# A change to a kernel

A Trainium2 kernel in Tile for eight cores. Each change is traced through the code before it is run; then its result is given, and at the end why.

## The inputs

From the reference program:

~~~python
kernel_name = 'mk_macaron_d1_jaxref_r8_beb9ea'
_drawn_inputs = setup_float32
def setup_float32(seed: int=0):
    np.random.seed(seed)
    _w = jnp.asarray
    def _L0_attn_setup():
        import jax, jax.numpy as jnp
        import numpy as np
        D_MODEL = 128
        N_HEAD = 16
        HEAD_DIM = D_MODEL // N_HEAD
        EPS = 1e-06
        B, T = (4, 128)
        def _eml(x, agg, eps=EPS):
            return jnp.log(jnp.abs(x) + eps) - jnp.log(agg + eps)
        def _split_heads(t):
            b, s, _ = t.shape
            return t.reshape(b, s, N_HEAD, HEAD_DIM).transpose(0, 2, 1, 3)
        key = jax.random.key(0)
        k0, k1, k2, k3 = jax.random.split(key, 4)
        x = jax.random.normal(k0, (B, T, D_MODEL), dtype=jnp.float32)
        bound = 0.1 / np.sqrt(D_MODEL)
        w_qkv = jax.random.uniform(k1, (3 * D_MODEL, D_MODEL), jnp.float32, -bound, bound)
        w_ky = jax.random.uniform(k2, (D_MODEL, D_MODEL), jnp.float32, -bound, bound)
        w_proj = jax.random.uniform(k3, (D_MODEL, D_MODEL), jnp.float32, -bound, bound)
        return {'x': x, 'w_qkv': w_qkv, 'w_ky': w_ky, 'w_proj': w_proj}
    _L0_attn_in = _L0_attn_setup()
    def _L0_ffn_setup():
        import jax, jax.numpy as jnp
        import numpy as np
        S, N, D, F, E = (256, 8, 128, 512, 8)
        STD = 0.02
        key = jax.random.key(0)
        ks = jax.random.split(key, 5)
        x = jax.random.normal(ks[0], (S, N, D), dtype=jnp.float32)
        Wg = jax.random.normal(ks[1], (E, D), dtype=jnp.float32) * STD
        W1 = jax.random.normal(ks[2], (E, F, D), dtype=jnp.float32) * STD
        b1 = jnp.zeros((E, F), dtype=jnp.float32)
        W2 = jax.random.normal(ks[3], (E, D, F), dtype=jnp.float32) * STD
        b2 = jnp.zeros((E, D), dtype=jnp.float32)
        return {'x': x, 'Wg': Wg, 'W1': W1, 'b1': b1, 'W2': W2, 'b2': b2}
    _L0_ffn_in = _L0_ffn_setup()
    _d = {'L0_attn_x': _L0_attn_in['x'], 'L0_attn_w_qkv': _L0_attn_in['w_qkv'], 'L0_attn_w_ky': _L0_attn_in['w_ky'], 'L0_attn_w_proj': _L0_attn_in['w_proj'], 'L0_ffn_Wg': _L0_ffn_in['Wg'], 'L0_ffn_W1': _L0_ffn_in['W1'], 'L0_ffn_b1': _L0_ffn_in['b1'], 'L0_ffn_W2': _L0_ffn_in['W2'], 'L0_ffn_b2': _L0_ffn_in['b2']}
    _x0 = _d['L0_attn_x']
    _d['L0_attn_x'] = jax.random.normal(jax.random.fold_in(jax.random.key(0), 1), (4, 512, 128), dtype=_x0.dtype)
    del _x0
    return _d
def setup_float32(seed=0):
    import zlib
    import numpy as np
    out = dict(_drawn_inputs(seed))
    spreads = {'L0_ffn_b1': (0.0, 0.8), 'L0_ffn_b2': (0.0, 0.457)}
    factors = {'L0_attn_w_qkv': 8.0,
     'L0_attn_w_ky': 8.0,
     'L0_attn_w_proj': 8.0,
     'L0_ffn_Wg': 2.965,
     'L0_ffn_W1': 5.925,
     'L0_ffn_W2': 5.367}
    for name, (base, spread) in spreads.items():
        noise = np.random.default_rng([zlib.crc32(name.encode()), seed]).standard_normal(out[name].shape)
        drawn = base * np.exp(spread * noise) if base else spread * noise
        out[name] = jnp.asarray(drawn.astype(out[name].dtype))
    for name, factor in factors.items():
        out[name] = (out[name] * factor).astype(out[name].dtype)
    return out
def setup_inputs():
    return {k: jnp.asarray(v).astype(jnp.bfloat16) for k, v in setup_float32(0).items()}
~~~

## The kernel

This version passes the check below. Parts that the changes do not touch are left out, as marked.

~~~python
import math
from concourse import mybir, bass
from concourse.libnrt import get_dma_mask_from_physical, logical_to_physical_core_id, PhysicalAddress
AF = mybir.ActivationFunctionType
ALU = mybir.AluOpType
AX = mybir.AxisListType
PSUM = bass.MemoryType.PSUM
BF = mybir.dt.bfloat16
F16 = mybir.dt.float16
F32 = mybir.dt.float32
I32 = mybir.dt.int32
U32 = mybir.dt.uint32
ET = mybir.EngineType
EPS = 1e-6
CM = 96
C1, C2 = 64, 72
def input_shard_spec():
    return {
        "L0_attn_x": (("core_a", "core_b"), "hbm", None),
        "L0_attn_w_ky": ("hbm", None),
        "L0_ffn_W1": (("core_a", "core_b", "hbm"), None, None),
        "L0_ffn_W2": (("core_a", "core_b", "hbm"), None, None),
    }
def phys(arm, r):
    lg = arm.logical - arm.logical % 8 + r
    return logical_to_physical_core_id(lg % 128, arm.node_id_4, trn_type="TRN2")
def peer(arm, r):
    ph = phys(arm, r)
    pa = PhysicalAddress.from_phys(ph)
    return dict(pid=pa.pnc, routing_id=arm.pa.rid, dma_engine_mask=get_dma_mask_from_physical(arm.pa.phys, ph))
def incs(arm, srcs):
    return sum(bin(get_dma_mask_from_physical(phys(arm, s), arm.pa.phys)).count("1") for s in srcs)
ORDER = """
# ... lines 34 to 42 left out
ABS_ACT = {'111', '000', '001'}
CLIP_POOL = frozenset()
EVAC_ACT = {'KY1'}
def kernel(tc, ins, outs):
    nc = tc.nc
    with tc.sbuf_pool(name="cst", bufs=1) as cst, tc.sbuf_pool(name="wk", bufs=2) as wk, \
            tc.sbuf_pool(name="eb", bufs=6) as eb, tc.sbuf_pool(name="gb", bufs=4) as gbp, \
            tc.tile_pool(name="ps", bufs=3, space=PSUM) as pp, tc.tile_pool(name="ps1", bufs=1, space=PSUM) as pp1, \
            tc.manual_schedule(engines={ET.PE, ET.Activation, ET.DVE, ET.Pool, ET.SP}):
        body(tc, nc, ins, outs, cst, wk, eb, gbp, pp, pp1)
def body(tc, nc, ins, outs, cst, wk, eb, gbp, pp, pp1):
    x = ins["L0_attn_x"]
    out = outs[0]
    ve, ac, te, gp = nc.vector, nc.scalar, nc.tensor, nc.gpsimd
    def big():
        return pp.tile([128, 2, 512], F32, name="big")
    def bank(n):
        return pp1.tile([128, 512], F32, name=n)
    W1 = cst.tile([128, 8, 512], BF, name="W1")
    W2 = [cst.tile([128, 8, 256], BF, name="W2%d" % i) for i in range(2)]
    xall = cst.tile([128, 2, 256], BF, name="xall")
    oall = cst.tile([128, 2, 2, 64], BF, name="oall")
    every = cst.tile([128, 8, 256], BF, name="every")
    w1n = cst.tile([128, 4, 128], BF, name="w1n")
    w1v = ins["L0_ffn_W1"][0].rearrange("(f c) d -> f c d", c=4)
    nc.sync.dma_start(out=w1n[:], in_=w1v)
    xb = cst.tile([128, 2, 128], BF, name="xb")
    nc.scalar.dma_start(out=xb[:], in_=x[0].rearrange("(p t) d -> p t d", t=2))
    ac.preload_act_table_set("natural_log_exp_and_others")
    wgn = cst.tile([8, 128], BF, name="wgn")
    nc.sync.dma_start(out=wgn[:], in_=ins["L0_ffn_Wg"][:, :])
    w2n = cst.tile([128, 512], BF, name="w2n")
    nc.sync.dma_start(out=w2n[:], in_=ins["L0_ffn_W2"][0])
    b1z = cst.tile([128, 512], BF, name="b1z")
    ysb = cst.tile([128, 8, 128], BF, name="ysb")
    b2z = cst.tile([128, 128], BF, name="b2z")
    wpn = cst.tile([128, 128], BF, name="wpn")
    wqn = cst.tile([64, 4, 128], BF, name="wqn")
    dif = cst.tile([128, 128], F32, name="dif")
    gp.iota(dif[:], pattern=[[1, 128]], base=0, channel_multiplier=-1, allow_small_or_imprecise_dtypes=True)
    ones = cst.tile([128, 256], BF, name="ones")
    ve.memset(ones[:], 1.0)
    ident = cst.tile([128, 128], BF, name="ident")
    ve.tensor_scalar(out=ident[:], in0=dif[:], scalar1=0.0, scalar2=None, op0=ALU.is_equal)
# ... lines 87 to 89 left out
def body2(tc, nc, ins, out, cst, wk, eb, gbp, pp, pp1, cc, L):
# ... lines 91 to 93 left out
    ve, ac, te, gp = nc.vector, nc.scalar, nc.tensor, nc.gpsimd
    def big():
        return pp.tile([128, 2, 512], F32, name="big")
    def bank(n):
        return pp1.tile([128, 512], F32, name=n)
    ve.memset(b1z[:], 0.0)
    nc.sync.dma_start(out=b1z[0:8, :], in_=ins["L0_ffn_b1"][:, :])
    indf = cst.tile([128, 8], F32, name="indf")
    gp.iota(indf[:], pattern=[[1, 8]], base=0, channel_multiplier=-1, allow_small_or_imprecise_dtypes=True)
    iota8 = cst.tile([128, 8], F32, name="iota8")
    gp.iota(iota8[:], pattern=[[1, 8]], base=0, channel_multiplier=0, allow_small_or_imprecise_dtypes=True)
    io16 = cst.tile([128, 8 * C2], F16, name="io16")
    gp.iota(io16[:], pattern=[[1, 8 * C2]], base=0, channel_multiplier=0, allow_small_or_imprecise_dtypes=True)
    pidx = {}
    pidx[C1] = cst.tile([128, 4], F32, name="pidx64")
    gp.iota(pidx[C1][:], pattern=[[2 * C1, 4]], base=0, channel_multiplier=1, allow_small_or_imprecise_dtypes=True)
    pidx[C2] = cst.tile([128, 8], F32, name="pidx72")
# ... lines 111 to 113 left out
    etile = cst.tile([128, 16], F32, name="etile")
    gp.memset(etile[:], math.e)
    epsc = cst.tile([128, 1], F32, name="epsc")
    ve.memset(epsc[:], 1e-5)
    identf = cst.tile([128, 128], F32, name="identf")
    ve.tensor_scalar(out=identf[:], in0=dif[:], scalar1=0.0, scalar2=None, op0=ALU.is_equal)
    stri = cst.tile([128, 128], BF, name="stri")
    ve.tensor_scalar(out=stri[:], in0=dif[:], scalar1=0.0, scalar2=None, op0=ALU.is_gt)
    ind = cst.tile([128, 8, C2], BF, name="ind")
    ve.tensor_scalar(out=ind[:], in0=indf[:].unsqueeze(2).to_broadcast([128, 8, C2]), scalar1=0.0, scalar2=None, op0=ALU.is_equal)
    base = {}
    for c in (C1, C2):
        base[c] = cst.tile([128, 2, 8], BF, name="base%d" % c)
        ve.tensor_scalar(out=base[c][:], in0=iota8[:].unsqueeze(1).to_broadcast([128, 2, 8]), scalar1=c / 128.0, scalar2=None, op0=ALU.mult)
    id16 = cst.tile([128, 128], F16, name="id16")
    utri = cst.tile([128, 128], BF, name="utri")
    cmf = cst.tile([128, 128], F32, name="cmf")
    cmc = cst.tile([128, 128], I32, name="cmc")
    cmi = cst.tile([128, 512], I32, name="cmi")
    cm2 = cst.tile([128, 384], I32, name="cm2")
    ve.tensor_scalar(out=utri[:], in0=dif[:], scalar1=0.0, scalar2=None, op0=ALU.is_ge)
    ve.tensor_scalar(out=cmf[:], in0=utri[:], scalar1=-1.0, scalar2=None, op0=ALU.mult)
    ve.tensor_copy(out=cmc[:], in_=cmf[:])
    gp.memset(cmi[:], 0x7fffffff)
    gp.memset(cm2[:], 0x7fffffff)
    zer = cst.tile([128, 128], BF, name="zer")
    gp.memset(zer[:], 0.0)
    def transposes(v, srcs, idn=ident, w=128):
        for i, s in enumerate(srcs):
            te.transpose(out=v[0:s.shape[1], i * w:i * w + s.shape[0]], in_=s, identity=idn[0:s.shape[0], 0:s.shape[0]])
    def warm(o, n, rhs):
        for _ in range(n):
            te.matmul(o, lhsT=ident[:], rhs=rhs, start=True, stop=True, skip_group_check=True)
    def bigbf():
        return big()[:].rearrange("p a b -> p (a b)").bitcast(BF)
    def ln_stats(src):
        mv = wk.tile([128, 2, 2], F32, name="mv")
        st = wk.tile([128, 2, 6], F32, name="st")
        for t in range(2):
            ve.bn_stats(out=st[:, t, :], in_=src[:, t, :])
        for t in range(2):
            ve.bn_aggr(out=mv[:, t, :], in_=st[:, t, :])
        rs = wk.tile([128, 2], F32, name="rs")
        ac.activation(out=rs[:], in_=mv[:, :, 1], func=AF.Ln, bias=epsc[:])
        ac.activation(out=rs[:], in_=rs[:], func=AF.Exp, scale=-0.5)
        return mv, rs
    nc.sync.dma_start(out=wpn[:], in_=ins["L0_attn_w_proj"][:, :])
    def fill(n, h=None, bk="b"):
        o = bank(bk)[:, 0:128] if h is None else h.fillers()
        for _ in range(n):
            te.matmul(o, lhsT=ident[:], rhs=ones[:, 0:o.shape[1]], start=h is None or h.C == C1, stop=True, skip_group_check=True)
# ... lines 165 to 168 left out
    xT0 = cst.tile([128, 256], F32, name="xT0")
    v2 = bigbf()
    transposes(v2, [xb[:, t, :] for t in range(2)])
    w1t = cst.tile([128, 512], BF, name="w1t")
    w2t = [cst.tile([128, 256], BF, name="w2t%d" % i) for i in range(2)]
    wgt = cst.tile([128, 8], F32, name="wgt")
    wgf = cst.tile([8, 128], F32, name="wgf")
    wgm = cst.tile([8, 1], F32, name="wgm")
    ve.tensor_scalar(out=wgf[:], in0=wgn[:], scalar1=-1.0 / 128, scalar2=0.0, op0=ALU.mult, op1=ALU.add, accum_out=wgm[:])
    ac.activation(out=w1t[:, 0:256], in_=v[:, 0:256], func=AF.Copy)
    ve.tensor_copy(out=w1t[:, 256:512], in_=va1[:, 0:256])
    inc1 = cc.remote_dma_broadcast_einops(W1[:], w1t[:], remote_sem=cc.sems[0], repeat="R p f -> S p R f")
    ve.tensor_scalar(out=wgf[:], in0=wgn[:], scalar1=wgm[:], scalar2=None, op0=ALU.add)
    ac.activation(out=xT0[:], in_=v2[:, 0:256], func=AF.Copy)
    wpad = cst.tile([128, 3, 8, 32], BF, name="wpad")
    va = cst.tile([128, 4, 8, 9], BF, name="va")
# ... lines 185 to 188 left out
    st0 = wk.tile([128, 2, 6], F32, name="st")
    ve.bn_stats(out=st0[:, 0, :], in_=xb[:, 0, :])
    ve.tensor_copy(out=wgt[:], in_=wgp[:, 0:8])
    ve.bn_stats(out=st0[:, 1, :], in_=xb[:, 1, :])
    mv0 = wk.tile([128, 2, 2], F32, name="mv")
    for t in range(2):
        ve.bn_aggr(out=mv0[:, t, :], in_=st0[:, t, :])
    ve.tensor_scalar(out=id16[:], in0=dif[:], scalar1=0.0, scalar2=None, op0=ALU.is_equal)
    for o in (cmi[:, 0:128], cm2[:, 0:128]):
        ve.tensor_tensor(out=o, in0=o, in1=cmc[:], op=ALU.bitwise_and)
    wgs = cst.tile([128, 2, 8], BF, name="wgs")
    rs0 = wk.tile([128, 2], F32, name="rs")
    ac.activation(out=rs0[:], in_=mv0[:, :, 1], func=AF.Ln, bias=epsc[:])
    ac.activation(out=rs0[:], in_=rs0[:], func=AF.Exp, scale=-0.5)
    stats1 = (mv0, rs0)
    if True:
        def w2_transposes():
            v = bigbf()
            transposes(v, [w2n[:].rearrange("d (f c) -> d c f", c=4)[:, c, :] for c in range(4)])
            for i in range(2):
                ac.activation(out=w2t[i][:], in_=v[:, i * 256:(i + 1) * 256], func=AF.Copy)
        def w2_broadcast():
            return [cc.remote_dma_broadcast_einops(W2[i][:], w2t[i][:], remote_sem=cc.sems[(1, 8)[i]], repeat="R p f -> S p R f") for i in range(2)]
        class Hidden:
            def __init__(self, C):
                self.C, self.t = C, {}
            def tile(self, j):
                if j not in self.t:
                    self.t[j] = big()
                return self.t[j]
            def piece(self, j, i, c):
                C = self.C
                if C == C1:
                    return self.tile(j % 3)[:, j // 3, (4 * i + c) * C:(4 * i + c + 1) * C]
                if j < 3:
                    return self.tile(j)[:, i, c * C:(c + 1) * C]
                return self.tile(i)[:, c // 2, (4 + c % 2) * C:(5 + c % 2) * C]
            def gelu(self, j, g):
                C = self.C
                if C == C1:
                    n = 2 if j == 3 else 1
                    f, h = g[:].rearrange("p a b -> p (a b)"), self.tile(j % 3)[:, j // 3, :]
                    return [(h[:, i * 512 // n:(i + 1) * 512 // n], f[:, i * 512 // n:(i + 1) * 512 // n]) for i in range(n)]
                if j < 3:
                    return [(self.tile(j)[:, :, 0:4 * C], g[:])]
                return [(self.tile(i)[:, :, 4 * C:6 * C], g[:, i, :].rearrange("p (a b) -> p a b", a=2)) for i in range(2)]
            def fillers(self):
                return self.tile(1)[:, 1, 384:512] if self.C == C1 else self.tile(1)[:, 0, 480:512]
            def proj(self, t):
                return self.tile(2)[:, t, 320:448]
            def bias(self, j):
                for c in range(4):
                    for i in range(2):
                        te.matmul(self.piece(j, i, c), lhsT=b1z[:].rearrange("p (f c) -> p c f", c=4)[:, c, :], rhs=ind[:, 2 * j + i, 0:self.C],
                                  start=(c == 0 and (i == 0 if self.C == C1 else j < 3)), stop=False, skip_group_check=True)
        def logits(xTt, C):
            return logits_x(xTt), logits_b(C)
        def logits_x(xTt):
            lg = bank("a")
            for t in range(2):
                te.matmul(lg[:, t * 8:t * 8 + 8], lhsT=xTt(t), rhs=wgt[:], start=(t == 0), stop=True, skip_group_check=True)
            return lg
        def logits_b(C):
            rk = bank("b")
            te.matmul(rk[:, 0:16], lhsT=ones[:, 0:128], rhs=base[C][:].rearrange("p a b -> p (a b)"), start=True, stop=False, skip_group_check=True)
            return rk
        ohb = cst.tile([128, 256], BF, name="ohb")
        y64 = cst.tile([128, 4, 128], BF, name="y64")
        def moe(src, xTt, dst, first, stats, hs, lr=None, srcp=None, post=None):
            C = C1 if first else C2
            NS, H = 8 * C, 4 * C
# ... lines 260 to 262 left out
            lz = wk.tile([128, 16], F32, name="lz")
            mx = wk.tile([128, 2, 8], F32, name="mx")
            ix = wk.tile([128, 2, 8], U32, name="ix")
            oh = wk.tile([128, 2, 8], BF, name="oh")
            xn = wk.tile([128, 2, 128], BF, name="xn")
            def norm(t, eng):
                eng.tensor_scalar(out=xn[:, t, :], in0=src[:, t, :], scalar1=mv[:, t, 0:1], scalar2=rs[:, t:t + 1], op0=ALU.subtract, op1=ALU.mult)
            if first:
# ... lines 271 to 285 left out
            ve.tensor_tensor(out=oh[:], in0=iota8[:].unsqueeze(1).to_broadcast([128, 2, 8]), in1=ix[:, :, 0:1].to_broadcast([128, 2, 8]), op=ALU.is_equal)
            if first:
                norm(1, ve)
            def onehot_rows(eng):
                vo = bank("a")[:].bitcast(BF)
                transposes(vo, [oh[:, t, :] for t in range(2)])
                if eng is ve:
                    ve.tensor_copy(out=ohb[0:8], in_=vo[0:8, 0:256])
                else:
                    ac.activation(out=ohb[0:8], in_=vo[0:8, 0:256], func=AF.Copy)
            z = wk.tile([128, 2, 8], F32, name="zl")
            sl = wk.tile([128, 2], F32, name="sl")
            jk = wk.tile([128, 2, 8], F32, name="jk")
            P = wk.tile([128, 2, NS], BF, name="P")
            se = wk.tile([128, 2], F32, name="se")
            def zops():
                for t in range(2):
                    gp.tensor_scalar(out=z[:, t, :], in0=lz[:, t * 8:t * 8 + 8], scalar1=mx[:, t, 0:1], scalar2=rs[:, t:t + 1], op0=ALU.subtract, op1=ALU.mult)
                zf = z[:].rearrange("p a b -> p (a b)")
                gp.tensor_tensor(out=zf, in0=etile[:], in1=zf, op=ALU.pow)
            def slots():
                for t in range(2):
                    ve.scalar_tensor_tensor(out=jk[:, t, :], in0=rk[:, t * 8:t * 8 + 8], scalar=1.0, in1=oh[:, t, :], op0=ALU.mult, op1=ALU.mult, accum_out=sl[:, t:t + 1])
            def place(i, ts=(0, 1)):
                for t in ts:
                    ve.tensor_scalar(out=P[:, t, i * H:(i + 1) * H], in0=io16[:, i * H:(i + 1) * H], scalar1=sl[:, t:t + 1], scalar2=None, op0=ALU.is_equal)
            if first:
                norm(0, gp)
                incw2 = w2_broadcast()
# ... lines 315 to 327 left out
            for t in range(2):
                te.matmul(rk[:, 16:24], lhsT=ones[:, 0:128], rhs=oh[:, t, :], start=False, stop=True, skip_group_check=True)
            if first:
                for j in (2, 0, 3):
                    hs.bias(j)
            else:
                fill(52, hs)
            if not first:
                mv = wk.tile([128, 2, 2], F32, name="mv")
                st = wk.tile([128, 2, 6], F32, name="st")
                for t in range(2):
                    ve.bn_stats(out=st[:, t, :], in_=srcp[:, t, :])
                ac.activation(out=src[:], in_=srcp, func=AF.Copy)
                for t in range(2):
                    ve.bn_aggr(out=mv[:, t, :], in_=st[:, t, :])
            slots()
            NR = 128 if first else CM + 1
            NB = 128 if first else CM
            slb = wk.tile([128, 2, NR], F16, name="slb%d" % C)
            if not first:
                gp.tensor_scalar(out=slb[:, :, CM], in0=ix[:, :, 0], scalar1=float(C), scalar2=float(C), op0=ALU.mult, op1=ALU.add)
            gp.tensor_copy(out=slb[:, :, 0:NB], in_=sl[:].unsqueeze(2).to_broadcast([128, 2, NB]))
            if first:
                zops()
                gp.memset(ysb[64:CM].rearrange("p a b -> p (a b)"), 0.0)
                nc.sync.dma_start(out=ysb[CM:CM + 1], in_=ins["L0_ffn_b2"][:, :].unsqueeze(0))
            s16 = wk.tile([128, 256], F16, name="s16")
            def slot_rows(bc):
                for t in range(2):
                    te.matmul(bc[0:NR, t * 128:(t + 1) * 128], lhsT=slb[:, t, :], rhs=id16[:], start=(t == 0), stop=True, skip_group_check=True)
            cm = wk.tile([128, 1], F32, name="cm")
            def counts():
                ve.tensor_reduce(out=cm[:], in_=rk[:, 16:24], axis=AX.X, op=ALU.max)
            if first:
                place(0)
                counts()
            else:
                rs = wk.tile([128, 2], F32, name="rs")
                ac.activation(out=rs[:], in_=mv[:, :, 1], func=AF.Ln, bias=epsc[:])
                ac.activation(out=rs[:], in_=rs[:], func=AF.Exp, scale=-0.5)
                ac.preload_act_table_set("gelu_and_others")
                place(0)
                place(1, (0,))
                norm(0, ve)
                norm(1, ve)
                zops()
                place(1, (1,))
                counts()
            if first:
                place(1)
            xdp = [bank("a"), bank("b")]
            X = lambda i: xdp[i]
            for i in range(2):
                for t in range(2):
                    te.matmul(X(i)[:, 0:H], lhsT=xn[:, t, :], rhs=P[:, t, i * H:(i + 1) * H], start=(t == 0), stop=(t == 1))
            xd = wk.tile([128, 2, H], BF, name="xd")
            if not first:
                fill(4, hs)
            for i in range(2):
                for q in range(2):
                    o, w = xd[:, i, q * 2 * C:(q + 1) * 2 * C], X(i)[:, q * 2 * C:(q + 1) * 2 * C]
                    if i == 0:
                        ve.tensor_copy(out=o, in_=w)
                    else:
                        ac.activation(out=o, in_=w, func=AF.Copy)
            xdf = xd[:].rearrange("p a b -> p (a b)")
            if first:
                gp.memset(wpad[:].rearrange("p a b c -> p (a b c)"), 0.0)
                gp.memset(va[:].rearrange("p a b c -> p (a b c)"), 1.0)
# ... lines 397 to 400 left out
            def mat1(j):
                for i in range(2):
                    e = 2 * j + i
                    for c in range(4):
                        te.matmul(hs.piece(j, i, c), lhsT=W1[:, e, c * 128:(c + 1) * 128], rhs=xdf[:, e * C:(e + 1) * C],
                                  start=False, stop=(c == 3), skip_group_check=True)
                g = gbp.tile([128, 2, 4 * C], BF, name="g")
                for a, b in hs.gelu(j, g):
                    ac.activation(out=b, in_=a, func=AF.Gelu)
                gs.append(g)
            def mat2_pair(j, o, half):
                for c in (2 * half, 2 * half + 1):
                    for i in range(2):
                        te.matmul(o[64 * i:64 * i + 64, 0:128], lhsT=gs[j][:, i, c * C:c * C + 64], rhs=W2[half][:, 2 * j + i, c % 2 * 128:(c % 2 + 1) * 128],
                                  start=(c == 0), stop=(c == 3), skip_group_check=True)
            def mat2(j, i, o, own=False):
                for c in range(4):
                    te.matmul(o, lhsT=gs[j][:, i, c * C:(c + 1) * C], rhs=W2[c // 2][:, 2 * j + i, c % 2 * 128:(c % 2 + 1) * 128],
                              start=(c == 0 and (own or i == 0)), stop=(c == 3), skip_group_check=True)
            def comb1(o, e, y, t, start, last):
                te.matmul(o, lhsT=PT[0:NR, e, t * 128:(t + 1) * 128], rhs=y[0:NR, e, :], start=start, stop=last, skip_group_check=True)
            mat1(0)
            if first:
                mat1(1)
            bc = bank("a")
            slot_rows(bc)
            if not first:
                mat1(1)
            ve.tensor_copy(out=s16[0:NR], in_=bc[0:NR, 0:256])
            ci = wk.tile([128, 1], I32, name="ci")
            ve.tensor_copy(out=ci[:], in_=cm[:])
            PT = cst.tile([128, 4 if first else 8, 256], BF, name="PT%d" % C)
            def place_out(*es, eng=ve):
                for e in es:
                    eng.tensor_scalar(out=PT[0:NR, e, :], in0=s16[0:NR, :], scalar1=pidx[C][0:NR, e:e + 1], scalar2=None, op0=ALU.is_equal)
            if not first:
                place_out(6, eng=gp)
            place_out(0, 1, 2, 3)
            pr = wk.tile([128, 2], F32, name="pr")
            def probs():
                ve.tensor_reduce(out=se[:], in_=z[:], axis=AX.X, op=ALU.add)
                ve.tensor_scalar(out=pr[:], in0=se[:], scalar1=2.0, scalar2=None, op0=ALU.mult)
                ve.reciprocal(out=pr[:], in_=pr[:])
            mat1(2)
            if not first:
                ys = [bank("b")]
                for i in range(2):
                    mat2(0, i, ys[0][0:C, i * 128:(i + 1) * 128])
            mat1(3)
            if first:
                onehot_rows(ve)
            def copy(on_ve, o, i):
                if on_ve:
                    ve.tensor_copy(out=o, in_=i)
                else:
                    ac.activation(out=o, in_=i, func=AF.Copy)
            if first:
                o = [bank("b"), big()[:, 0, :], big()[:, 0, :], bank("a")]
                for j in range(3):
                    mat2_pair(j, o[j], 0)
# ... lines 461 to 465 left out
            else:
                def copy2(j, on_ve):
                    copy(on_ve, ysb[0:C, 2 * j:2 * j + 2, :].rearrange("p a b -> p (a b)"), ys[j][0:C, 0:256])
                def pair(j):
                    for i in range(2):
                        mat2(j, i, ys[j][0:C, i * 128:(i + 1) * 128])
                ys.append(bank("a"))
                pair(1)
                copy2(0, True)
                ys.append(big()[:, 0, :])
                pair(2)
                place_out(4)
                y3 = [big()[:, 0, :], bank("a")]
                mat2(3, 0, y3[0][0:C, 0:128], True)
                copy2(1, True)
                place_out(5, 7)
                copy2(2, False)
                yc = [bank("b")[:, 0:128], big()[:, 0, 0:128]]
                for e in range(2):
                    comb1(yc[0], e, ysb, 0, e == 0, False)
                mat2(3, 1, y3[1][0:C, 0:128], True)
                copy(True, ysb[0:C, 6, :], y3[0][0:C, 0:128])
                copy(False, ysb[0:C, 7, :], y3[1][0:C, 0:128])
                probs()
                for t, es in ((0, (2, 3, 4, 5, 6)), (1, (0, 1, 2)), (0, (7,)), (1, (3, 4, 5, 6, 7))):
                    for e in es:
                        comb1(yc[t], e, ysb, t, e == 0, e == 7)
            if first:
                ac.preload_act_table_set("natural_log_exp_and_others")
                probs()
                yc = [big()[:, 0, 0:128], big()[:, 0, 0:128]]
                for t in range(2):
                    for e in range(3):
                        comb1(yc[t], e, y64, t, e == 0, False)
                    te.matmul(yc[t], lhsT=ohb[:, t * 128:(t + 1) * 128], rhs=b2z[:], start=False, stop=False, skip_group_check=True)
                    comb1(yc[t], 3, y64, t, False, True)
            rv = nc.values_load(ci[0:1, 0:1], engines=(ET.PE, ET.Activation, ET.DVE), min_val=0, max_val=256)
            for t in range(2):
                ve.scalar_tensor_tensor(out=dst[:, t, :], in0=yc[t], scalar=pr[:, t:t + 1], in1=src[:, t, :], op0=ALU.mult, op1=ALU.add)
            if post:
                fill(20, bk="a")
                post()
            with tc.If(rv > C, preferred_fallthrough_block=False):
                ohf = wk.tile([128, 2, 8], F32, name="ohf")
                ve.tensor_copy(out=ohf[:], in_=oh[:])
                vo = bigbf()
                transposes(vo, [oh[:, t, :] for t in range(2)])
                ohT = wk.tile([8, 256], BF, name="ohT")
                ve.tensor_copy(out=ohT[:], in_=vo[0:8, 0:256])
                vx = bigbf()
                xm = wk.tile([128, 2, 8, 128], BF, name="xm")
                for t in range(2):
                    for e in range(8):
                        ve.tensor_scalar(out=xm[:, t, e, :], in0=xn[:, t, :], scalar1=ohf[:, t, e:e + 1], scalar2=None, op0=ALU.mult)
                transposes(vx, [xm[:, t, e, :] for e in range(8) for t in range(2)])
                xmT = wk.tile([128, 8, 256], BF, name="xmT")
                ve.tensor_copy(out=xmT[:].rearrange("p a b -> p (a b)"), in_=vx[:, 0:2048])
                h = big()
                for c in range(4):
                    o = h[:, c // 2, (c % 2) * 256:(c % 2) * 256 + 256]
# ... lines 526 to 528 left out
                g = gbp.tile([128, 4, 256], BF, name="gd", bufs=1)
                ac.activation(out=g[:].rearrange("p a b -> p (a b)"), in_=h[:].rearrange("p a b -> p (a b)"), func=AF.Gelu)
                if first:
                    ac.preload_act_table_set("natural_log_exp_and_others")
                bs = bank("a")
                acc = wk.tile([128, 2, 128], F32, name="acc")
                for t in range(2):
                    te.matmul(bs[:, t * 128:(t + 1) * 128], lhsT=ohT[:, t * 128:(t + 1) * 128], rhs=b2z[0:8], start=(t == 0), stop=True, skip_group_check=True)
                ve.tensor_copy(out=acc[:].rearrange("p a b -> p (a b)"), in_=bs[:, 0:256])
                for t in range(2):
                    y = big()
                    for c in range(4):
                        for k in range(2):
                            te.matmul(y[:, k, :], lhsT=g[:, c, t * 128:(t + 1) * 128], rhs=W2[c // 2][:, 4 * k:4 * k + 4, c % 2 * 128:(c % 2 + 1) * 128],
                                      start=(c == 0), stop=(c == 3))
                    for e in range(8):
                        ve.scalar_tensor_tensor(out=acc[:, t, :], in0=y[:, e // 4, (e % 4) * 128:(e % 4) * 128 + 128], scalar=ohf[:, t, e:e + 1],
                                                in1=acc[:, t, :], op0=ALU.mult, op1=ALU.add)
                    ve.scalar_tensor_tensor(out=dst[:, t, :], in0=acc[:, t, :], scalar=pr[:, t:t + 1], in1=src[:, t, :], op0=ALU.mult, op1=ALU.add)
                if post:
                    post()
        x1 = cst.tile([128, 2, 128], F32, name="x1")
        mv = wk.tile([128, 2, 2], F32, name="mv")
        st = wk.tile([128, 2, 6], F32, name="st")
        rs = wk.tile([128, 2], F32, name="rs")
        xn = wk.tile([128, 2, 128], BF, name="xn")
        def ln2():
            for t in range(2):
                ve.bn_stats(out=st[:, t, :], in_=x1[:, t, :])
            for t in range(2):
                ve.bn_aggr(out=mv[:, t, :], in_=st[:, t, :])
            ac.activation(out=rs[:], in_=mv[:, :, 1], func=AF.Ln, bias=epsc[:])
            ac.activation(out=rs[:], in_=rs[:], func=AF.Exp, scale=-0.5)
            for t in range(2):
                ve.tensor_scalar(out=xn[:, t, :], in0=x1[:, t, :], scalar1=mv[:, t, 0:1], scalar2=rs[:, t:t + 1], op0=ALU.subtract, op1=ALU.mult)
        moe(xb, lambda t: xT0[:, t * 128:(t + 1) * 128], x1, True, stats1, None, post=ln2)
        v = bigbf()
        transposes(v, [wqn[:, i, :] for i in range(4)])
        wv = cst.tile([128, 64], BF, name="wv")
        for i, j in ((0, 0), (3, 2), (1, 1)):
            ac.activation(out=wpad[:, j, :, 0:8], in_=v[:, i * 128:i * 128 + 64].rearrange("p (h j) -> p h j", j=8), func=AF.Copy)
        wpt = cst.tile([128, 128], BF, name="wpt")
        xnT = cst.tile([128, 256], BF, name="xnT")
        xnTr = xnT[:].rearrange("d (p t) -> d t p", t=2)
        fill(5)
        v0, v1 = bank("a")[:].bitcast(BF), bigbf()
        transposes(v0, [xn[:, 0, :]])
        ac.activation(out=xnTr[:, 0, :], in_=v0[:, 0:128], func=AF.Copy)
        transposes(v1, [xn[:, 1, :]])
        ve.tensor_copy(out=xnTr[:, 1, :], in_=v1[:, 0:128])
        for arm in tc.SwitchCoreId([ET.Pool], n=512):
            r = arm.logical % 8
            for d in (r ^ 1, r):
                cc.remote_dma(xall[:, r & 1, :], xnT[:], remote_sem=cc.sems[2], **peer(arm, d))
            cc.wait_inc(cc.sems[2], incs(arm, (r, r ^ 1)), acquire=[xall[:]])
        ac.activation(out=wv[:], in_=v[:, 256:320], func=AF.Copy)
        v2 = bigbf()
        transposes(v2, [wpn[:]])
        ac.activation(out=wpt[:], in_=v2[:, 0:128], func=AF.Copy)
        v = big()
        x1T = cst.tile([128, 256], F32, name="x1T")
        for t in range(2):
            te.transpose(out=v[:, 0, t * 128:(t + 1) * 128], in_=x1[:, t, :], identity=identf[:])
        ac.activation(out=x1T[:], in_=v[:, 0, 0:256], func=AF.Copy)
        ve.tensor_copy(out=wgs[:, 0, :], in_=wgt[:])
        ve.tensor_tensor(out=wgs[:, 1, :], in0=wgt[:], in1=wgs[:, 0, :], op=ALU.subtract)
        wpp = bank("b")
        wps = cst.tile([128, 2, 8], BF, name="wps")
        for i in range(2):
            te.matmul(wpp[:, 0:8], lhsT=wpn[:], rhs=wgs[:, i, :], start=(i == 0), stop=(i == 1))
        ve.tensor_copy(out=wps[:, 0, :], in_=wpp[:, 0:8])
        ve.tensor_tensor(out=wps[:, 1, :], in0=wpp[:, 0:8], in1=wps[:, 0, :], op=ALU.subtract)
        ve.tensor_tensor(out=cm2[:, 256:384], in0=cm2[:, 256:384], in1=cmc[:], op=ALU.bitwise_and)
        xhl = cst.tile([128, 2, 2, 128], BF, name="xhl")
        gp.tensor_copy(out=xhl[:, 0], in_=x1[:])
        gp.tensor_tensor(out=xhl[:, 1], in0=x1[:], in1=xhl[:, 0], op=ALU.subtract)
        xa = xall[:].rearrange("p a b -> p (a b)")
        scale = 1.0 / math.sqrt(8.0)
        qT = cst.tile([128, 2, 512], BF, name="qT")
        kT = cst.tile([128, 2, 512], BF, name="kT")
        kyT = cst.tile([128, 2, 512], BF, name="kyT")
        def proj(o, j, s):
            te.matmul(o, lhsT=wpad[:, j, 4 * s:4 * s + 4, :].rearrange("p a b -> p (a b)"), rhs=xa, start=True, stop=True)
        cum = cst.tile([128, 4, 8, 9], F32, name="cum")
        KT = ([(0, 0, 512)], [(1, 0, 384)], [(2, 0, 256), (3, 256, 128)])
        WD = (512, 384, 384)
        e15 = math.exp(15.0)
        c0 = cst.tile([128, 4, 2, 4], F32, name="c0")
        c1 = cst.tile([128, 2, 4, 4], F32, name="c1")
        cbx = cst.tile([128, 2, 4, 4, 32], BF, name="cbx")
        qc = cst.tile([128, 2, 512], BF, name="qc")
        dl = cst.tile([128, 32], F32, name="dl")
        nd = cst.tile([128, 4, 8, 9], F32, name="nd")
        R = {}
        def key(c):
            return '%d%d%d' % c
        def scores(c, lhs, rhs):
            s, pr, kk = c
            p = big()
            for kt, col, n in KT[kk]:
                for m in range(2):
                    hh = 2 * pr + m
                    te.matmul(p[:, m, col:col + n], lhsT=lhs[32 * hh:32 * hh + 32, s, kt * 128:(kt + 1) * 128],
                              rhs=rhs[32 * hh:32 * hh + 32, s, kt * 128:512], start=(col == 0), stop=True, skip_group_check=True)
            return p
        def diag(t, kk):
            if kk < 2:
                gp.affine_select(out=t[:, :, 0:128], in_=t[:, :, 0:128], compare_op=ALU.is_ge, fill=0.0, base=0,
                                 pattern=[[0, 2], [1, 128]], channel_multiplier=-1)
            else:
                dv = t[:].rearrange("p m (b c) -> p m b c", b=2)[:, :, :, 0:128]
                gp.affine_select(out=dv, in_=dv, compare_op=ALU.is_ge, fill=0.0, base=0,
                                 pattern=[[0, 2], [0, 2], [1, 128]], channel_multiplier=-1)
        def blocks(c):
            s, pr, kk = c
            for m in range(2):
                for kt, col, n in KT[kk]:
                    for qt in range(kt, 4):
                        yield m, kt, qt, col + (qt - kt) * 128
        def t_LY(c):
            R['ly', c] = scores(c, kyT, qT)
        def t_EX(c):
            n = WD[c[2]]
            R['e', c] = e = eb.tile([128, 2, 512], BF, name="e")
            ac.activation(out=e[:, :, 0:n], in_=R['ly', c][:, :, 0:n], func=AF.Exp)
        def t_CLIP(c):
            n = WD[c[2]]
            e = R['e', c]
            eng = gp if key(c) in CLIP_POOL else ve
            eng.tensor_scalar(out=e[:, :, 0:n], in0=e[:, :, 0:n], scalar1=e15, scalar2=1.0 / e15, op0=ALU.min, op1=ALU.max)
        def t_MASK(c):
            diag(R['e', c], c[2])
        def t_AGG(c):
            s, pr, kk = c
            for m, kt, qt, col in blocks(c):
                o = 288 + s * 16 + qt * 4 + 2 * pr + m
                te.matmul(R['av'][:, o:o + 1], lhsT=R['e', c][:, m, col:col + 128], rhs=ones[:, 0:1], start=False, stop=(kk == 2), skip_group_check=True)
        def recips(s, h):
            ag = R['av'][:, 288 + 16 * s:304 + 16 * s].rearrange("p (a b) -> p a b", a=4)[:, :, h]
            ve.tensor_scalar(out=c1[:, s, :, h], in0=ag, scalar1=3 * EPS, scalar2=None, op0=ALU.add)
            ve.tensor_scalar(out=c0[:, :, s, h], in0=ag, scalar1=2 * EPS, scalar2=None, op0=ALU.add)
            ve.reciprocal(out=c1[:, s, :, h], in_=c1[:, s, :, h])
        def spread(eng, s, qt, h, n):
            eng.tensor_copy(out=cbx[:, s, qt, h], in_=c1[:, s, qt, h].unsqueeze(3).to_broadcast([128, 4, n, 32]))
        def t_CA(g):
            s, pr = g
            h = slice(2 * pr, 2 * pr + 2)
            recips(s, h)
            spread(ve, s, slice(0, 4), h, 2)
        def t_CA1():
            recips(1, slice(0, 4))
        def t_CX1():
            spread(gp, 1, slice(0, 4), slice(0, 4), 4)
        def spread_t(s, h, rows):
            R['ct', s] = ct = bank("a")
            for qt in range(4):
                te.matmul(ct[rows, qt * 128:(qt + 1) * 128], lhsT=cbx[:, s, qt, h, :].rearrange("p a b -> p (a b)"),
                          rhs=ident[:], start=(qt == 0), stop=True, skip_group_check=True)
        def t_CT(g):
            s, pr = g
            spread_t(s, slice(2 * pr, 2 * pr + 2), slice(64 * pr, 64 * pr + 64))
        def t_CT1():
            spread_t(1, slice(0, 4), slice(0, 128))
        def t_CB(g):
            s, pr = g
            h = slice(64 * pr, 64 * pr + 64)
            ve.tensor_tensor(out=qc[h, s, :], in0=qT[h, s, :], in1=R['ct', s][h, :], op=ALU.mult)
        def t_CB1():
            ve.tensor_tensor(out=qc[:, 1, :], in0=qT[:, 1, :], in1=R['ct', 1][:, :], op=ALU.mult)
        def t_Z(c):
            R['zp', c] = scores(c, kT, qc)
        def t_ABS(c):
            kk = c[2]
            n = WD[kk]
            R['z', c] = z = eb.tile([128, 2, 512], F32, name="z", bufs=8)
            zp = R['zp', c]
            if key(c) in ABS_ACT:
                ac.activation(out=z[:, :, 0:n], in_=zp[:, :, 0:n], func=AF.Abs)
            else:
                msk = (cmi[:, 0:n] if kk < 2 else cm2[:]).unsqueeze(1).to_broadcast([128, 2, n])
                ve.tensor_tensor(out=z[:, :, 0:n].bitcast(I32), in0=zp[:, :, 0:n].bitcast(I32), in1=msk, op=ALU.bitwise_and)
        def t_ZM(c):
            diag(R['z', c], c[2])
        def t_LN(c):
            n = WD[c[2]]
            R['w', c] = w = gbp.tile([128, 2, 512], BF, name="w")
            ac.activation(out=w[:, :, 0:n], in_=R['z', c][:, :, 0:n], func=AF.Ln, bias=1.0)
# ... lines 716 to 728 left out
        def evac(n, o, i):
            if n in EVAC_ACT:
                ac.activation(out=o, in_=i, func=AF.Copy)
            else:
                ve.tensor_copy(out=o, in_=i)
        def t_PQ0():
            R['pq0'] = bank("a")
            proj(R['pq0'][:], 0, 0)
        def t_PY0():
            R['py0'] = bank("b")
            proj(R['py0'][:], 2, 0)
        def t_Q0():
            ac.activation(out=qT[:, 0, :], in_=R['pq0'][:], func=AF.Copy, scale=scale)
        def t_KYa():
            ve.tensor_copy(out=kyT[:, 0, 0:128], in_=R['py0'][:, 0:128])
        def t_KYb():
            ve.tensor_copy(out=kyT[:, 0, 128:512], in_=R['py0'][:, 128:512])
        def t_PQ1():
            R['pq1'] = big()
            proj(R['pq1'][:, 0, :], 0, 1)
        def t_PY1():
            R['py1'] = big()
            proj(R['py1'][:, 0, :], 2, 1)
        def t_Q1():
            if 'Q1' in EVAC_ACT:
                ac.activation(out=qT[:, 1, :], in_=R['pq1'][:, 0, :], func=AF.Copy, scale=scale)
            else:
                ve.tensor_scalar(out=qT[:, 1, :], in0=R['pq1'][:, 0, :], scalar1=scale, scalar2=None, op0=ALU.mult)
        def t_KY1():
            evac('KY1', kyT[:, 1, :], R['py1'][:, 0, :])
        def t_PK(s):
            R['pk', s] = big()
            proj(R['pk', s][:, 0, :], 1, s)
        def t_K(s):
            evac('K.%d' % s, kT[:, s, :], R['pk', s][:, 0, :])
        def t_V():
            R['av'] = bank("b")
            te.matmul(R['av'][:, 0:320], lhsT=zer[:], rhs=xa[:, 0:320], start=True, stop=False, skip_group_check=True)
            R['pv'] = p = bank("a")
            for t in range(4):
                te.matmul(p[:, t * 64:(t + 1) * 64], lhsT=xa[:, t * 128:(t + 1) * 128], rhs=wv[:], start=(t == 0), stop=True, skip_group_check=True)
        def t_VA():
            ve.tensor_copy(out=va[:, :, :, 0:8].rearrange("p a b c -> p (a b) c"), in_=R['pv'][:, 0:256].rearrange("p (a c) -> p a c", c=8))
        def t_CUM():
            R['pc'] = pc = bank("a")
            for qt in range(4):
                for kt in range(qt + 1):
                    te.matmul(pc[:, qt * 72:(qt + 1) * 72], lhsT=utri[:] if kt == qt else ones[:, 0:128], rhs=va[:, kt].rearrange("p a b -> p (a b)"),
                              start=(qt == 0 and kt == 0), stop=(kt == qt), skip_group_check=True)
        def t_CUMV():
            evac('CUMV', cum[:].rearrange("p a b c -> p (a b c)"), R['pc'][:, 0:288])
        def t_DR():
            ve.reciprocal(out=c0[:].rearrange("p a b c -> p (a b c)"), in_=c0[:].rearrange("p a b c -> p (a b c)"))
        def t_DL():
            ac.activation(out=dl[:], in_=c0[:].rearrange("p a b c -> p (a b c)"), func=AF.Ln, scale=EPS, bias=1.0)
        def t_ND():
            gp.tensor_tensor(out=nd[:].rearrange("p a b c -> p (a b) c"), in0=cum[:].rearrange("p a b c -> p (a b) c"),
                             in1=dl[:].unsqueeze(2).to_broadcast([128, 32, 9]), op=ALU.mult)
            gp.tensor_scalar(out=nd[:, :, :, 8], in0=nd[:, :, :, 8], scalar1=EPS, scalar2=None, op0=ALU.add)
        osb = cst.tile([128, 4, 8, 8], BF, name="osb")
        rd = cst.tile([128, 4, 8], F32, name="rd")
        def finish(h, n, av):
            ve.tensor_tensor(out=nd[:, :, h, :], in0=nd[:, :, h, :], in1=av, op=ALU.add)
            ve.reciprocal(out=rd[:, :, h], in_=nd[:, :, h, 8])
            ve.tensor_tensor(out=osb[:, :, h, :], in0=nd[:, :, h, 0:8], in1=rd[:, :, h].unsqueeze(3).to_broadcast([128, 4, n, 8]), op=ALU.mult)
        def t_NA():
            finish(slice(0, 6), 6, R['av'][:, 0:288].rearrange("p (a b c) -> p a b c", a=4, b=8)[:, :, 0:6, :])
        def t_NB():
            finish(slice(6, 8), 2, R['av2'][:, 0:72].rearrange("p (a b c) -> p a b c", a=4, b=2))
# ... lines 798 to 828 left out
        oT = wk.tile([128, 256], BF, name="oT")
        ve.tensor_copy(out=oT[:], in_=v[:, 0:256])
# ... lines 831 to 837 left out
        x2 = cst.tile([128, 2, 128], F32, name="x2")
        x2p = hs.tile(2)[:, :, 320:448]
        x3 = cst.tile([128, 2, 128], BF, name="x3")
# ... lines 841 to 851 left out
~~~

## The check

Each version is built for the chip and then run in the instruction-level simulator with its race detector on. The run must end, and the outputs must be finite and agree with the reference within bounds. A version can fail by a data race, a semaphore race, a deadlock, NaN or inf, wrong values, a read of memory that it has not written, or a refusal by the build. The simulator fills memory that was never written with NaN and refuses most reads of bytes that still belong to an earlier tile. Tile gives a tile its slot at its first write; tiles of one tag take their slots in the order in which the code first writes them, while other ready work may be reordered; a deadlock over slots is found when the kernel is built.

## Change 1, to the kernel above

~~~diff
--- before.py
+++ after.py
@@ -115,6 +115,8 @@
     gp.memset(etile[:], math.e)
     epsc = cst.tile([128, 1], F32, name="epsc")
     ve.memset(epsc[:], 1e-5)
+    halves = cst.tile([128, 2], F32, name="halves")
+    gp.memset(halves[:], 0.5)
     identf = cst.tile([128, 128], F32, name="identf")
     ve.tensor_scalar(out=identf[:], in0=dif[:], scalar1=0.0, scalar2=None, op0=ALU.is_equal)
     stri = cst.tile([128, 128], BF, name="stri")
@@ -306,9 +308,9 @@
             def slots():
                 for t in range(2):
                     ve.scalar_tensor_tensor(out=jk[:, t, :], in0=rk[:, t * 8:t * 8 + 8], scalar=1.0, in1=oh[:, t, :], op0=ALU.mult, op1=ALU.mult, accum_out=sl[:, t:t + 1])
-            def place(i, ts=(0, 1)):
+            def place(i, ts=(0, 1), eng=ve):
                 for t in ts:
-                    ve.tensor_scalar(out=P[:, t, i * H:(i + 1) * H], in0=io16[:, i * H:(i + 1) * H], scalar1=sl[:, t:t + 1], scalar2=None, op0=ALU.is_equal)
+                    eng.tensor_scalar(out=P[:, t, i * H:(i + 1) * H], in0=io16[:, i * H:(i + 1) * H], scalar1=sl[:, t:t + 1], scalar2=None, op0=ALU.is_equal)
             if first:
                 norm(0, gp)
                 incw2 = w2_broadcast()
@@ -341,6 +343,8 @@
                 for t in range(2):
                     ve.bn_aggr(out=mv[:, t, :], in_=st[:, t, :])
             slots()
+            if not first:
+                place(1, (0,), gp)
             NR = 128 if first else CM + 1
             NB = 128 if first else CM
             slb = wk.tile([128, 2, NR], F16, name="slb%d" % C)
@@ -358,6 +362,12 @@
             cm = wk.tile([128, 1], F32, name="cm")
             def counts():
                 ve.tensor_reduce(out=cm[:], in_=rk[:, 16:24], axis=AX.X, op=ALU.max)
+            ci = wk.tile([128, 1], I32, name="ci")
+            regs = nc.alloc_registers("rv%d" % C, engines=(ET.PE, ET.Activation, ET.DVE))
+            def load_count(*es):
+                for e in es:
+                    nc.reg_load(regs[e], ci[0:1, 0:1])
+            pr = wk.tile([128, 2], F32, name="pr")
             if first:
                 place(0)
                 counts()
@@ -365,14 +375,19 @@
                 rs = wk.tile([128, 2], F32, name="rs")
                 ac.activation(out=rs[:], in_=mv[:, :, 1], func=AF.Ln, bias=epsc[:])
                 ac.activation(out=rs[:], in_=rs[:], func=AF.Exp, scale=-0.5)
+                place(0)
+                nb = wk.tile([128, 2], F32, name="nb")
+                ve.scalar_tensor_tensor(out=nb[:], in0=mx[:, :, 0], scalar=-1.0, in1=rs[:], op0=ALU.mult, op1=ALU.mult)
+                for t in range(2):
+                    ac.activation(out=z[:, t, :], in_=lz[:, t * 8:t * 8 + 8], func=AF.Exp, scale=rs[:, t:t + 1], bias=nb[:, t:t + 1], accum_out=se[:, t:t + 1])
                 ac.preload_act_table_set("gelu_and_others")
-                place(0)
-                place(1, (0,))
+                gp.tensor_tensor(out=pr[:], in0=halves[:], in1=se[:], op=ALU.divide)
+                counts()
+                ve.tensor_copy(out=ci[:], in_=cm[:])
                 norm(0, ve)
                 norm(1, ve)
-                zops()
                 place(1, (1,))
-                counts()
+                load_count(ET.DVE)
             if first:
                 place(1)
             xdp = [bank("a"), bank("b")]
@@ -427,20 +442,18 @@
             if not first:
                 mat1(1)
             ve.tensor_copy(out=s16[0:NR], in_=bc[0:NR, 0:256])
-            ci = wk.tile([128, 1], I32, name="ci")
-            ve.tensor_copy(out=ci[:], in_=cm[:])
+            if first:
+                ve.tensor_copy(out=ci[:], in_=cm[:])
             PT = cst.tile([128, 4 if first else 8, 256], BF, name="PT%d" % C)
             def place_out(*es, eng=ve):
                 for e in es:
                     eng.tensor_scalar(out=PT[0:NR, e, :], in0=s16[0:NR, :], scalar1=pidx[C][0:NR, e:e + 1], scalar2=None, op0=ALU.is_equal)
             if not first:
-                place_out(6, eng=gp)
+                place_out(5, 6, 7, eng=gp)
             place_out(0, 1, 2, 3)
-            pr = wk.tile([128, 2], F32, name="pr")
             def probs():
-                ve.tensor_reduce(out=se[:], in_=z[:], axis=AX.X, op=ALU.add)
-                ve.tensor_scalar(out=pr[:], in0=se[:], scalar1=2.0, scalar2=None, op0=ALU.mult)
-                ve.reciprocal(out=pr[:], in_=pr[:])
+                ve.tensor_reduce(out=se[:], in_=z[:].unsqueeze(2).to_broadcast([128, 2, 2, 8]), axis=AX.XY, op=ALU.add)
+                ve.reciprocal(out=pr[:], in_=se[:])
             mat1(2)
             if not first:
                 ys = [bank("b")]
@@ -449,6 +462,7 @@
             mat1(3)
             if first:
                 onehot_rows(ve)
+                load_count(ET.DVE)
             def copy(on_ve, o, i):
                 if on_ve:
                     ve.tensor_copy(out=o, in_=i)
@@ -475,18 +489,16 @@
                 ys.append(big()[:, 0, :])
                 pair(2)
                 place_out(4)
-                y3 = [big()[:, 0, :], bank("a")]
+                y3 = [big()[:, 0, :], big()[:, 0, :]]
                 mat2(3, 0, y3[0][0:C, 0:128], True)
                 copy2(1, True)
-                place_out(5, 7)
                 copy2(2, False)
-                yc = [bank("b")[:, 0:128], big()[:, 0, 0:128]]
+                yc = [bank("b")[:, 0:128], bank("a")[:, 0:128]]
                 for e in range(2):
                     comb1(yc[0], e, ysb, 0, e == 0, False)
                 mat2(3, 1, y3[1][0:C, 0:128], True)
                 copy(True, ysb[0:C, 6, :], y3[0][0:C, 0:128])
                 copy(False, ysb[0:C, 7, :], y3[1][0:C, 0:128])
-                probs()
                 for t, es in ((0, (2, 3, 4, 5, 6)), (1, (0, 1, 2)), (0, (7,)), (1, (3, 4, 5, 6, 7))):
                     for e in es:
                         comb1(yc[t], e, ysb, t, e == 0, e == 7)
@@ -499,12 +511,16 @@
                         comb1(yc[t], e, y64, t, e == 0, False)
                     te.matmul(yc[t], lhsT=ohb[:, t * 128:(t + 1) * 128], rhs=b2z[:], start=False, stop=False, skip_group_check=True)
                     comb1(yc[t], 3, y64, t, False, True)
-            rv = nc.values_load(ci[0:1, 0:1], engines=(ET.PE, ET.Activation, ET.DVE), min_val=0, max_val=256)
-            for t in range(2):
-                ve.scalar_tensor_tensor(out=dst[:, t, :], in0=yc[t], scalar=pr[:, t:t + 1], in1=src[:, t, :], op0=ALU.mult, op1=ALU.add)
+            load_count(ET.PE, ET.Activation)
+            def result(y):
+                for t in range(2):
+                    ve.scalar_tensor_tensor(out=dst[:, t, :], in0=y[t], scalar=pr[:, t:t + 1], in1=src[:, t, :], op0=ALU.mult, op1=ALU.add)
+            if first:
+                result(yc)
             if post:
                 fill(20, bk="a")
                 post()
+            rv = nc.snap(regs, donate=True, min_val=0, max_val=256)
             with tc.If(rv > C, preferred_fallthrough_block=False):
                 ohf = wk.tile([128, 2, 8], F32, name="ohf")
                 ve.tensor_copy(out=ohf[:], in_=oh[:])
@@ -530,7 +546,7 @@
                 ac.activation(out=g[:].rearrange("p a b -> p (a b)"), in_=h[:].rearrange("p a b -> p (a b)"), func=AF.Gelu)
                 if first:
                     ac.preload_act_table_set("natural_log_exp_and_others")
-                bs = bank("a")
+                bs = big()[:, 0, :]
                 acc = wk.tile([128, 2, 128], F32, name="acc")
                 for t in range(2):
                     te.matmul(bs[:, t * 128:(t + 1) * 128], lhsT=ohT[:, t * 128:(t + 1) * 128], rhs=b2z[0:8], start=(t == 0), stop=True, skip_group_check=True)
@@ -544,9 +560,16 @@
                     for e in range(8):
                         ve.scalar_tensor_tensor(out=acc[:, t, :], in0=y[:, e // 4, (e % 4) * 128:(e % 4) * 128 + 128], scalar=ohf[:, t, e:e + 1],
                                                 in1=acc[:, t, :], op0=ALU.mult, op1=ALU.add)
-                    ve.scalar_tensor_tensor(out=dst[:, t, :], in0=acc[:, t, :], scalar=pr[:, t:t + 1], in1=src[:, t, :], op0=ALU.mult, op1=ALU.add)
+                if first:
+                    result([acc[:, t, :] for t in range(2)])
+                else:
+                    for t in range(2):
+                        ve.scalar_tensor_tensor(out=src[:, t, :], in0=acc[:, t, :], scalar=pr[:, t:t + 1], in1=src[:, t, :], op0=ALU.mult, op1=ALU.add)
+                    ve.memset(pr[:], 0.0)
                 if post:
                     post()
+            if not first:
+                result(yc)
         x1 = cst.tile([128, 2, 128], F32, name="x1")
         mv = wk.tile([128, 2, 2], F32, name="mv")
         st = wk.tile([128, 2, 6], F32, name="st")
@@ -570,11 +593,12 @@
         wpt = cst.tile([128, 128], BF, name="wpt")
         xnT = cst.tile([128, 256], BF, name="xnT")
         xnTr = xnT[:].rearrange("d (p t) -> d t p", t=2)
-        fill(5)
         v0, v1 = bank("a")[:].bitcast(BF), bigbf()
         transposes(v0, [xn[:, 0, :]])
         ac.activation(out=xnTr[:, 0, :], in_=v0[:, 0:128], func=AF.Copy)
+        fill(2)
         transposes(v1, [xn[:, 1, :]])
+        fill(3)
         ve.tensor_copy(out=xnTr[:, 1, :], in_=v1[:, 0:128])
         for arm in tc.SwitchCoreId([ET.Pool], n=512):
             r = arm.logical % 8
~~~

### Trace

1. Hunks in order.
 - `halves` [128,2] F32 in `cst`, memset on Pool.
 - `place` gains `eng`.
 - Second call: `place(1, (0,), gp)` after `slots()`.
 - `ci` and `pr` move up, with `regs` and `load_count` added beside them.
 - Second call: `zops()` gives way to `nb`, two ACT Exps with `accum_out=se`, and a Pool divide into `pr`; `counts` and the `ci` copy come earlier.
 - `ci` copy at the old place only if `first`.
 - `place_out(5, 6, 7)` on Pool; `probs` reduces a doubled view.
 - DVE register load in the first call.
 - `y3[1]` moves to tag big, `yc[1]` to bank a; second-call `probs()` removed.
 - `values_load` becomes `load_count` plus `nc.snap`; `result` comes after the `If` in the second call.
 - `bs` moves from bank a to big; overflow results are rewritten.
 - `fill(5)` becomes `fill(2)` and `fill(3)`.

2. New names. `gp.memset(halves[:], 0.5)` precedes its only reader. `nb` is written on DVE before the Exps. `pr` is written by the divide (second) or by `probs` (first) before `result`. The additions are some bytes per partition before padding, so no space sum is needed.

3. Does `place` on Pool leave a hole in `P`? With C=72, H=288, Pool fills `P[:,0,288:576]`, `place(0)` fills both t at 0:288, and `place(1,(1,))` fills `P[:,1,288:576]`. All four quarters are written before the X matmuls. `sl` comes from `slots()` just above. Operands are SBUF, and Pool already runs this form in `place_out(6, eng=gp)`.

4. Is the probability the same? Old z was (lz-mx)*rs, then e**z. Now `nb` = -mx*rs, and Exp computes rs*lz+nb, the same value. `lz`, `mx`, `rs` are `wk` tiles in SBUF. `se[:, t:t+1]` receives the eight-term sum, and 0.5/se equals the old 1/(2*se). The Exps stand before `preload_act_table_set("gelu_and_others")`, behind Ln and Exp of the set that holds both. The Trainium skill's page on activation LUTs warns that a function missing from the active set gives wrong results silently, but says that this is normally prevented by a load before every activation that needs one; this order avoids a further table switch.

5. Can the ACT, DVE and Pool waits form a ring? DVE issues `place(0)`, then `nb`, which waits for ACT's `rs`. ACT's `rs` waits for `bn_aggr`, earlier on DVE. ACT's Exps wait for `nb`; Pool's divide waits for `se`. DVE's following `counts`, `ci` copy and norms wait on none of these later results. Pool's `slb` writes stand before the divide, so `slot_rows` is not behind it. No ring.

6. First-call `probs`: `z` [128,2,8] viewed as [128,2,2,8] and reduced over XY gives [128,2], each twice the sum; the reciprocal is 0.5/sum. `zops()` on Pool still fills `z` in that branch. Shapes agree.

7. `ci`: the second call copies it right after `counts()`. `rk` is in bank b, and `xdp`'s bank b is first written after that read. In the first call the copy stays after `s16`, with the DVE load after `onehot_rows`. PE and ACT loads follow later. All three registers are loaded before `snap`. Nothing printed rewrites these registers. The loads read an SBUF tile through an access pattern, which Tile tracks, so the DVE copy is ordered before them. Whether `alloc_registers`, `reg_load` and `snap` accept these exact arguments is not stated; the risk remains small and open.

8. PSUM in the second call: three big slots (6 banks) plus a and b make 8. Before, the big writes after the hidden tiles were `ys[2]`, `y3[0]`, `yc[1]`; now they are `ys[2]`, `y3[0]`, `y3[1]`: three again. The hidden tiles 0, 1, 2 are last read by gelus of `mat1(2)` and `mat1(3)`, earlier on ACT, and `srcp` reads of tile 2 precede `slots()`. So each new tile gets a slot without waiting on a later PE instruction.

9. Bank a: `ys[1]` is read by `copy2(1, True)`, then `yc[1]` is first written at `comb1(yc[1], 0, ...)`. That copy stands earlier in DVE's list and needs only `pair(1)`. Bank b: `ys[0]` is read by `copy2(0, True)`, then `yc[0]`. `mat2(3, 1, ..., True)` has own=True, so c=0 starts the group in its new bank. The `yc` groups start at e=0 and end at e=7, in different banks, so neither start flag can clear the other.

10. PT: `place_out(4)` on DVE, 0 to 3 on DVE, 5 to 7 on Pool cover all eight. Pool waits for `s16`, which DVE writes before 0 to 3. `comb1` reads e=5 much later. `PT72` has rows 0:97, and `pidx[C2]` has eight columns; partly left out, but the same columns were used before.

11. Keeping `yc` alive across the `If`: does the body take its banks? It uses `bigbf` twice, `h`, `bs`, and `y` twice, all big; `bs = big()[:, 0, :]` is exactly what removes the bank a claim. `fill(20, bk="a")` would block on `yc[1]` if the second call had a `post`. That call is in the lines left out (841 to 851). The printed `post=ln2` belongs to the first call only, and no fault can be rested on the hidden one.

12. Overflow arithmetic. Second call taken: `src` += acc*pr, `pr` = 0, then `dst` = yc*0 + `src`. `yc` is a finite sum of written `ysb` rows, so the zero product is clean. Not taken: `dst` = yc*pr + `src`. The memset comes after both `t` reads on DVE. First call: `result` on `acc` after both `t`, before `post()`, replacing `dst` completely. `src` in the second call is `x2`, an SBUF copy, so it may be written.

13. Does the not-taken path lose a wait on Pool's `pr` or PE's `yc`? `result` after the `If` depends on both. Those producers precede the `If`, and Tile generates the waits, as it does for `x1` used after the first `If`. The join itself is builder behaviour, not shown; no printed line breaks it.

14. Fillers: `fill(2)` and `fill(3)` each take bank b with PE as the only accessor, while `v0` is in bank a and `v1` in big. `o[0]` in bank b was consumed within the first `moe`. `wpp` comes later in the same tag order. `ones` is [128,256], and 128 columns are used.

15. Weighing: no fault follows from the printed lines. The riskiest new access is reading `yc` in banks a and b after the `If`; `bs = big()[:, 0, :]` closes it. Residual doubts are the unseen second-call arguments and the split register load. The forecast is that the version passes.

Verdict before the run: it passes the check (chance of passing: 79 in 100).

### Result

The version was refused by the build.

~~~text
AssertionError: tensor_tensor on nc.gpsimd: divide with in0 dt.float32, in1 dt.float32 and out dt.float32 has no Pool-engine datapath: with a floating-point out the Pool engine runs only pow, or add, subtract and mult on floating-point inputs (neuron-cc: NCC_IBIR766 "the Pool engine only supports pow/add/subtract/mult for float TensorTensor", or NCC_IXCG966 / NCC_IXCG083 when in0 is a 32- or 64-bit integer); use nc.vector.tensor_tensor
~~~

## Trying a fix

The message refuses a Pool `tensor_tensor` whose op is divide, with `in0`, `in1` and `out` all float32. Only `gp.tensor_tensor(out=pr[:], in0=halves[:], in1=se[:], op=ALU.divide)` fits: `halves`, `se` and `pr` are F32 tiles, and change 1 added that line. For a float output Pool runs pow, or add, subtract and mult on float inputs, so no order of events matters. The other printed Pool `tensor_tensor` lines use pow, subtract and mult. A repair has to give `pr` = 0.5/`se` by allowed operations. A VectorE reciprocal and a multiply by 0.5 would also do, but in the divide's place would make DVE wait for both Exps before `counts()`; step 5 relies on it not waiting. Pow with exponent -1, as `zops` uses pow, then a multiply by 0.5, keeps the work on Pool.

~~~diff
--- before.py
+++ after.py
@@ -116,6 +116,6 @@
     epsc = cst.tile([128, 1], F32, name="epsc")
     ve.memset(epsc[:], 1e-5)
-    halves = cst.tile([128, 2], F32, name="halves")
-    gp.memset(halves[:], 0.5)
+    negone = cst.tile([128, 2], F32, name="negone")
+    gp.memset(negone[:], -1.0)
     identf = cst.tile([128, 128], F32, name="identf")
     ve.tensor_scalar(out=identf[:], in0=dif[:], scalar1=0.0, scalar2=None, op0=ALU.is_equal)
@@ -382,5 +382,6 @@
                     ac.activation(out=z[:, t, :], in_=lz[:, t * 8:t * 8 + 8], func=AF.Exp, scale=rs[:, t:t + 1], bias=nb[:, t:t + 1], accum_out=se[:, t:t + 1])
                 ac.preload_act_table_set("gelu_and_others")
-                gp.tensor_tensor(out=pr[:], in0=halves[:], in1=se[:], op=ALU.divide)
+                gp.tensor_tensor(out=pr[:], in0=se[:], in1=negone[:], op=ALU.pow)
+                gp.tensor_scalar(out=pr[:], in0=pr[:], scalar1=0.5, scalar2=None, op0=ALU.mult)
                 counts()
                 ve.tensor_copy(out=ci[:], in_=cm[:])
~~~

Pow on float32 tiles is already run by Pool in `zops`, and multiply is a Pool operation too. `se` sums eight exponentials whose largest is near 1, so it lies between about 1 and 8 and the power is finite. The tile count and space are unchanged, and DVE still does not wait for `se`. The remaining risk is a fault the refusal hid: the split register load, or `yc` read after the `If` with a second-call `post` unseen. Chance of passing: 77 in 100.

The patched version passed the check.

The pass confirms that the divide was the refused line and that Pool's pow and multiply give values within the bounds; the patched version was not run on a chip. The patch cures the fault and keeps the change whole, at the price of one more Pool instruction. A VectorE reciprocal placed after DVE's norms would be another place to mend. The pass also clears the forecast's doubts on the register load and on `yc`, for this check.

## Why change 1 failed

The rule that decides the case is the build's own: the operations that Pool's two-tensor instruction may run with a floating-point output are a short list, and divide is not on it. Before the change the kernel kept within it: `probs` took the reciprocal on VectorE, `ve.reciprocal(out=pr[:], in_=pr[:])`, and the only two-tensor operation that `zops` gave Pool was pow.

On a chip. The build refuses this version, so no program exists and nothing reaches a chip.

The trace in hindsight. Step 4 left the gap. Its arithmetic holds, "0.5/se" against "the old 1/(2*se)", but it never asked whether Pool can divide. Step 5 named the divide again, only for ordering, and step 2 checked only that `halves` and `pr` are written before they are read. Step 3 did consider legality for the moved `place`, but the divide got no such test.

A sign was printed: the change gave Pool an operation that no printed Pool line used, while every printed reciprocal is on `ve`. The divide needed support of its own. The exact list of permitted operations stands only in the message.

Step 15 ranked the reads of `yc` after the `If` as the riskiest access, and step 7 left the register load as the open doubt. The patched version keeps both and passed, so neither was a fault for this check. The forecast of a pass in step 15 was wrong, because its weighing left the divide out.

To carry over. When a change puts a two-tensor float operation on Pool, check the operation itself as well as the memory and dtypes: by the build's message only pow, add, subtract and mult are allowed there, so a divide must become a pow with exponent -1 and a multiply, or go elsewhere, such as to a VectorE reciprocal.
